# A change to a kernel

A Trainium2 kernel in Tile for eight cores. Each change is traced through the code before it is run; then its result is given, and at the end why.

## The inputs

From the reference program:

~~~python
kernel_name = 'mk_seq_postln_d1_jaxref_r4_2083a7'
~~~

The reference program's inputs, by name, type and shape, before any split over the cores:

~~~text
L0_attn_x: bfloat16 [8, 1024, 256]
L0_attn_ln_g: bfloat16 [256]
L0_attn_ln_b: bfloat16 [256]
L0_attn_w_qkv: bfloat16 [768, 256]
L0_attn_b_qkv: bfloat16 [768]
L0_attn_w_ent: bfloat16 [1, 256]
L0_attn_b_ent: bfloat16 [1]
L0_attn_w_out: bfloat16 [256, 256]
L0_attn_b_out: bfloat16 [256]
L0_ffn_w_gate: bfloat16 [704, 256]
L0_ffn_w_up: bfloat16 [704, 256]
L0_ffn_w_down: bfloat16 [256, 704]
~~~

## The kernel

This version passes the check below.

~~~python
import contextlib
import concourse.bass as bass
import concourse.tile as tile
from concourse import mybir
A = mybir.AluOpType
AF = mybir.ActivationFunctionType
X = mybir.AxisListType.X
F32 = mybir.dt.float32
F16 = mybir.dt.float16
BF = mybir.dt.bfloat16
U16 = mybir.dt.uint16
PSUM = bass.MemoryType.PSUM
P = 128
NT = 8
H = 256
NH = 16
I = 704
IS = I // 8
G = 4
WSLOT = 4 * IS + 6 * 32
SC = 16384.0
RND = 1.5 * 2.0**32
PB = {"s2": 3, "pv": 1}
def input_shard_spec():
    eight = ("core_a", "core_b", "hbm")
    return {
        "L0_attn_x": (eight, None, None),
        "L0_ffn_w_gate": (eight, None),
        "L0_ffn_w_up": (eight, None),
        "L0_ffn_w_down": (eight, None),
    }
def kernel(tc, ins, outs):
    nc = tc.nc
    V, S, T, Q, D = nc.vector, nc.scalar, nc.tensor, nc.gpsimd, nc.sync
    out = outs[0]
    x_d = ins["L0_attn_x"][0]
    wqkv_d = ins["L0_attn_w_qkv"]
    bqkv_d = ins["L0_attn_b_qkv"]
    world = [list(range(8))]
    with contextlib.ExitStack() as es:
        const = es.enter_context(tc.tile_pool(name="const", bufs=1))
        work = es.enter_context(tc.tile_pool(name="work", bufs=4))
        pw = es.enter_context(tc.tile_pool(name="pw", bufs=20))
        ps = es.enter_context(tc.tile_pool(name="ps", bufs=2, space=PSUM))
        def mm(dtype=F32, tag="s2"):
            if dtype == F32:
                return ps.tile([P, 512], F32, name=tag + "f", tag=tag, bufs=PB[tag])
            return ps.tile([P, 1024], dtype, name=tag + "h", tag=tag, bufs=PB[tag])
        def big():
            return ps.tile([P, 2, 512], F32, name="s1", tag="s1", bufs=2)
        warm = const.tile([P, 512], BF, name="warm")
        V.memset(warm[:], 0.0)
        def dummy(n):
            for _ in range(n):
                pt = mm(tag="s2")
                T.matmul(pt[:], warm[:, 0:128], warm[:], start=True, stop=True, skip_group_check=True)
        dummy(24)
        x_sb = const.tile([P, NT, H], BF, name="x_sb")
        xv = x_d.rearrange("(t p) h -> p t h", p=P)
        wq_sb = const.tile([P, 6, H], BF, name="wq_sb")
        wqv = wqkv_d.rearrange("(t p) h -> p t h", p=P)
        wo_sb = const.tile([P, 2, H], BF, name="wo_sb")
        wraw = const.tile([IS, 2, H], BF, name="wraw")
        draw = const.tile([32, I], BF, name="draw")
        D.dma_start(out=x_sb[:, 0:2, :], in_=xv[:, 0:2, :])
        S.dma_start(out=x_sb[:, 2:4, :], in_=xv[:, 2:4, :])
        Q.dma_start(out=wq_sb[:, 0:4, :], in_=wqv[:, 0:4, :])
        D.dma_start(out=x_sb[:, 4:6, :], in_=xv[:, 4:6, :])
        S.dma_start(out=x_sb[:, 6:8, :], in_=xv[:, 6:8, :])
        def colvec(name, src):
            b = const.tile([P, 2], BF, name=name + "_b")
            D.dma_start(out=b[:], in_=src.rearrange("(t p) -> p t", p=P))
            f = const.tile([P, 2], F32, name=name + "_f")
            Q.tensor_copy(f[:], b[:])
            return f
        g_sb = colvec("lng", ins["L0_attn_ln_g"][:])
        b_sb = colvec("lnb", ins["L0_attn_ln_b"][:])
        bqk_b = const.tile([P, 2, G], BF, name="bqk_b")
        V.memset(bqk_b[:], 0.0)
        for r in range(4):
            for s in range(2):
                src = bqkv_d[256 * s : 256 * s + 256].rearrange("(g r d) -> r d g", g=G, r=4)[r]
                D.dma_start(out=bqk_b[32 * r : 32 * r + 16, s, :], in_=src)
        went = const.tile([P, 2], BF, name="went")
        D.dma_start(out=went[:], in_=ins["L0_attn_w_ent"][0].rearrange("(t p) -> p t", p=P))
        bent = const.tile([1, 1], BF, name="bent")
        D.dma_start(out=bent[:], in_=ins["L0_attn_b_ent"][:].unsqueeze(0))
        bv = const.tile([1, H], BF, name="bv")
        D.dma_start(out=bv[:], in_=bqkv_d[512:768].unsqueeze(0))
        bo = const.tile([1, H], BF, name="bo")
        D.dma_start(out=bo[:], in_=ins["L0_attn_b_out"][:].unsqueeze(0))
        S.dma_start(out=wq_sb[:, 4:6, :], in_=wqv[:, 4:6, :])
        S.dma_start(out=wo_sb[:], in_=ins["L0_attn_w_out"].rearrange("(t p) h -> p t h", p=P))
        for s, nm in enumerate(("L0_ffn_w_gate", "L0_ffn_w_up")):
            D.dma_start(out=wraw[:, s, :], in_=ins[nm][:, :])
        D.dma_start(out=draw[:], in_=ins["L0_ffn_w_down"][:, :])
        ident_h = const.tile([P, P], F16, name="ident_h")
        ident_b = const.tile([P, P], BF, name="ident_b")
        ident_f = const.tile([P, P], F32, name="ident_f")
        Q.memset(ident_f[:], 0.0)
        Q.affine_select(out=ident_f[:], in_=ident_f[:], pattern=[[-1, P]], compare_op=A.not_equal, fill=1.0, base=0, channel_multiplier=1)
        V.tensor_copy(ident_b[:], ident_f[:])
        V.tensor_copy(ident_h[:], ident_f[:])
        ones = const.tile([1, 512], BF, name="ones")
        V.memset(ones[:], 1.0)
        nhalf = const.tile([P, 8], F32, name="nhalf")
        V.memset(nhalf[:], -0.5)
        wT = const.tile([P, 2, 2, 512], F16, name="wT")
        V.memset(wT[:], 0.0)
        v_sb = const.tile([P, NT, NH, 32], F16, name="v_sb")
        V.memset(v_sb[:], 0.0)
        V.memset(v_sb[:, :, :, 16:17], 1.0)
        mk = const.tile([P, 3, 4, P], BF, name="mk")
        Q.memset(mk[:, 0:2], -1e30)
        Q.memset(mk[:, 2], 0.0)
        Q.affine_select(out=mk[:, 0], in_=mk[:, 0], pattern=[[0, 4], [1, P]], compare_op=A.is_gt, fill=0.0, base=0, channel_multiplier=-1)
        Q.affine_select(out=mk[:, 1], in_=mk[:, 1], pattern=[[0, 4], [-1, P]], compare_op=A.is_gt, fill=0.0, base=0, channel_multiplier=1)
        def cover(dst, kind):
            T.matmul(dst, ident_b[:], mk[:, kind].rearrange("p a c -> p (a c)"), start=True, stop=False, skip_group_check=True)
        bqk = const.tile([P, 2, G], F32, name="bqk")
        Q.tensor_copy(bqk[:], bqk_b[:])
        onecol = const.tile([P, 1], F32, name="onecol")
        V.tensor_reduce(onecol[:], ident_f[:].rearrange("p (r j) -> p r j", r=4)[:, :, 16:17], mybir.AxisListType.XY, A.add)
        V.scalar_tensor_tensor(bqk[:, 1, :], onecol[:].to_broadcast([P, G]), 32.0, bqk[:, 1, :], A.mult, A.add)
        def stats(src, n):
            mv = work.tile([P, n, 2], F32, name="mv", tag=f"mv{n}", bufs=3)
            for t in range(n):
                st = work.tile([P, 6], F32, name="st", bufs=4)
                V.bn_stats(st[:], src(t))
                V.bn_aggr(mv[:, t, :], st[:])
            return mv
        def rstd_of(mv, n, eps):
            ve = work.tile([P, n], F32, name="ve", tag=f"ve{n}", bufs=3)
            V.tensor_scalar(ve[:], mv[:, :, 1], eps, None, A.add)
            rs = work.tile([P, n], F32, name="rs", tag=f"rs{n}", bufs=3)
            Q.tensor_tensor(rs[:], ve[:], nhalf[:, :n], A.pow)
            return rs
        def norm_on_act(dst, y):
            mv = stats(lambda t: y, 1)
            rs = rstd_of(mv, 1, 1e-5)
            nb = work.tile([P, 1], F32, name="nb", bufs=3)
            Q.tensor_scalar(nb[:], mv[:, 0, 0:1], rs[:, 0:1], -1.0, A.mult, A.mult)
            yield
            S.activation(dst, y, AF.Identity, scale=rs[:, 0:1], bias=nb[:, 0:1])
        def quant(dst, src, nb, mul_eng, out_eng, exact_ties=False, floor=1e-12, pfx="x", bufs=2, np_=P, lag=0):
            n = nb * 16
            b3 = lambda ap: ap.rearrange("p (b e) -> p b e", e=16)
            am = work.tile([P, nb], F32, name="am", tag=pfx + "am", bufs=bufs)[:np_]
            V.tensor_reduce(am, b3(src), X, A.max, apply_absolute_value=True)
            V.tensor_scalar(am, am, SC / 6.0, SC * floor, A.mult, A.max)
            ri = work.tile([P, nb], F32, name="ri", tag=pfx + "ri", bufs=bufs)[:np_]
            V.reciprocal(ri, am)
            v = work.tile([P, n], F16, name="v", tag=pfx + "v", bufs=bufs)[:np_]
            mul_eng.tensor_tensor(b3(v), b3(src), ri.unsqueeze(2).to_broadcast([np_, nb, 16]), A.mult)
            for _ in range(lag):
                yield
            u = v.bitcast(U16)
            if exact_ties:
                V.tensor_scalar(u, u, 255, None, A.add)
                V.tensor_scalar(u, u, 0xFE00, None, A.bitwise_and)
            else:
                V.tensor_scalar(u, u, RND, RND, A.add, A.subtract)
            out_eng.tensor_tensor(b3(dst), b3(v), am.unsqueeze(2).to_broadcast([np_, nb, 16]), A.mult)
            for _ in range(lag):
                yield
        wvT = const.tile([P, 2, H], F16, name="wvT")
        woT = const.tile([P, 2, H], F16, name="woT")
        for kt in range(2):
            pt = mm(BF)
            for t in range(4):
                T.transpose(pt[:, 128 * t : 128 * t + 128], wq_sb[:, t, 128 * kt : 128 * kt + 128], ident_b[:])
            for s in range(2):
                S.copy(
                    wT[:, kt, s, :].rearrange("p (g r j) -> p g r j", g=G, r=4)[:, :, :, 0:16],
                    pt[:, 256 * s : 256 * s + 256].rearrange("p (g r j) -> p g r j", g=G, r=4),
                )
        def vo_weights():
            for kt in range(2):
                pt = mm(BF)
                for t in range(2):
                    T.transpose(pt[:, 128 * t : 128 * t + 128], wq_sb[:, 4 + t, 128 * kt : 128 * kt + 128], ident_b[:])
                    T.transpose(pt[:, 256 + 128 * t : 384 + 128 * t], wo_sb[:, t, 128 * kt : 128 * kt + 128], ident_b[:])
                S.copy(wvT[:, kt, :], pt[:, 0:256])
                S.copy(woT[:, kt, :], pt[:, 256:512])
        xnT = const.tile([P, 2, NT * P], F16, name="xnT")
        qT = const.tile([P, G, NT * P], F16, name="qT")
        kT = const.tile([P, G, NT * P], F16, name="kT")
        def prep_qk(half):
            hs_ = slice(512 * half, 512 * half + 512)
            mv = stats(lambda t: x_sb[:, 4 * half + t, :], 4)
            rs = rstd_of(mv, 4, 1e-6)
            yield
            pb = big().bitcast(F16)
            ph = [pb[:, 0], pb[:, 1]]
            for tt in range(4):
                t = 4 * half + tt
                xh = work.tile([P, H], F16, name="xh", bufs=3)
                V.tensor_scalar(xh[:], x_sb[:, t, :], mv[:, tt, 0:1], rs[:, tt : tt + 1], A.subtract, A.mult)
                for kt in range(2):
                    T.transpose(ph[kt][:, 128 * tt : 128 * tt + 128], xh[:, 128 * kt : 128 * kt + 128], ident_h[:])
            yield
            for kt in range(2):
                V.tensor_scalar(xnT[:, kt, hs_], ph[kt][:, 0:512], g_sb[:, kt : kt + 1], b_sb[:, kt : kt + 1], A.mult, A.add)
            yield
            for g in range(G):
                pt = big()
                for s in range(2):
                    for kt in range(2):
                        T.matmul(pt[:, s, :], wT[:, kt, s, 128 * g : 128 * g + 128], xnT[:, kt, hs_], start=kt == 0, stop=kt == 1)
                if half == 0:
                    dummy(2)
                S.activation(qT[:, g, hs_], pt[:, 0, :], AF.Identity, bias=bqk[:, 0, g : g + 1])
                V.tensor_scalar(kT[:, g, hs_], pt[:, 1, :], bqk[:, 1, g : g + 1], None, A.add)
                yield
        gate = const.tile([P, NT], F32, name="gate")
        def prep_v(half):
            gs = slice(4 * half, 4 * half + 4)
            gp = mm()
            for t in range(4 * half, 4 * half + 4):
                for kt in range(2):
                    T.matmul(gp[:, t : t + 1], xnT[:, kt, 128 * t : 128 * t + 128], went[:, kt : kt + 1], start=kt == 0, stop=False)
                T.matmul(gp[:, t : t + 1], ones[:, 0:128], bent[:], start=False, stop=True)
            S.activation(gate[:, gs], gp[:, gs], AF.Tanh, scale=0.5)
            Q.tensor_scalar(gate[:, gs], gate[:, gs], 0.5, 0.5, A.mult, A.add)
            Q.tensor_scalar(gate[:, gs], gate[:, gs], 0.1, 2.0, A.max, A.min)
            yield
            for t in range(4 * half, 4 * half + 4):
                pt = mm()
                for kt in range(2):
                    T.matmul(pt[:, 0:H], xnT[:, kt, 128 * t : 128 * t + 128], wvT[:, kt, :], start=kt == 0, stop=False)
                T.matmul(pt[:, 0:H], ones[:, 0:128], bv[:], start=False, stop=True)
                S.activation(v_sb[:, t, :, 0:16], pt[:, 0:H].rearrange("p (h d) -> p h d", d=16), AF.Copy, scale=gate[:, t : t + 1])
                yield
        wmine = const.tile([P, WSLOT], BF, name="wmine")
        wall = const.tile([P, 8, WSLOT], BF, name="wall")
        def ffn_weights():
            wq = const.tile([IS, 2 * H], BF, name="wq")
            yield from quant(wq[:], wraw[:].rearrange("p s h -> p (s h)"), 32, Q, Q, exact_ties=True, pfx="w", bufs=1, np_=IS, lag=1)
            yield
            dq = const.tile([32, I], BF, name="dq")
            yield from quant(dq[:], draw[:], 44, Q, Q, exact_ties=True, pfx="h", bufs=2, np_=32, lag=1)
            Q.memset(wmine[64:P, 4 * IS + 160 : WSLOT], 0.0)
            yield
            pt = mm(BF)
            for kt in range(2):
                for s in range(2):
                    o = (2 * kt + s) * IS
                    T.transpose(pt[:, o : o + IS], wq[:, s * H + 128 * kt : s * H + 128 * kt + 128], ident_b[:IS, :IS])
            for j in range(6):
                w = min(128, I - 128 * j)
                T.transpose(pt[:w, 4 * IS + 32 * j : 4 * IS + 32 * j + 32], dq[:, 128 * j : 128 * j + w], ident_b[:32, :32])
            S.copy(wmine[:, 0 : 4 * IS + 160], pt[:, 0 : 4 * IS + 160])
            S.copy(wmine[:64, 4 * IS + 160 : WSLOT], pt[:64, 4 * IS + 160 : WSLOT])
            yield
            with tc.collective(replica_groups=world, shared_outs=[wall[:]], sems=1) as cw:
                (recv,) = cw.sems
                cw.remote_dma_broadcast_einops(wall[:], wmine[:], remote_sem=recv, repeat="R p f -> S p R f")
                cw.wait_inc(recv, 16, acquire=[wall[:]])
        def runs(i, u):
            if u == 0:
                for g in range(G):
                    yield g, i, 1, g
                return
            L, e = 4 * (u - 1), 4 * u
            while L < e:
                g, j = divmod(L, i)
                n = min(i - j, e - L)
                yield g, j, n, L - 4 * (u - 1)
                L += n
        def fill1(i):
            nb = i + 1
            qs = slice(P * i, P * i + P)
            bm = work.tile([P, 4, 4 * nb], F32, name="bm", tag="bm", bufs=2, padded_shape=[P, 4, 32])
            for u in range(nb):
                for r0 in (0, 2):
                    pt = big()
                    if u == 0:
                        for s in range(2):
                            cover(pt[:, s, :], 0)
                    prods = []
                    for g, j, n, z in runs(i, u):
                        for s in range(2):
                            w = slice(32 * (r0 + s), 32 * (r0 + s) + 32)
                            prods.append((pt[:, s, 128 * z : 128 * (z + n)], qT[w, g, qs], kT[w, g, 128 * j : 128 * (j + n)], u > 0))
                    yield prods
                    V.tensor_reduce(bm[:, r0 : r0 + 2, 4 * u : 4 * u + 4], pt[:].rearrange("p s (b c) -> p s b c", b=4), X, A.max, negate=True)
                    yield None
            nm = work.tile([P, NH], F32, name="nm", bufs=2)
            nv = nm[:].rearrange("p (g r) -> p r g", g=G)
            if i == 0:
                V.tensor_copy(nv, bm[:])
            else:
                V.tensor_reduce(nv, bm[:, :, 4:].rearrange("p r (g j) -> p r g j", g=G), X, A.min)
                V.tensor_tensor(nv, nv, bm[:, :, 0:4], A.min)
            nm_of[i] = nm
        def shift(i):
            qs = slice(P * i, P * i + P)
            pt = mm()
            T.transpose(pt[0:NH, 0:P], nm_of[i][:], ident_f[:])
            mT = work.tile([NH, P], F16, name="mT", bufs=2)
            S.activation(mT[:], pt[0:NH, 0:P], AF.Copy, scale=1.0 / 32.0)
            for g in range(G):
                D.dma_start(out=qT[16:P:32, g, qs], in_=mT[4 * g : 4 * g + 4, :])
        nm_of = {}
        po_of = {}
        def sums(i, u, pes):
            if u == 0:
                po_of[i] = ps.tile([P, G, P], F32, name="po", tag="pv", bufs=PB["pv"])
            po = po_of[i]
            for g, j, n, z in runs(i, u):
                for jj in range(n):
                    for r in range(4):
                        T.matmul(
                            po[32 * r : 32 * r + 32, g, :], v_sb[:, j + jj, 4 * g + r, :], pes[r][:, z + jj, :],
                            start=u == 0 and g == 0, stop=u == i, skip_group_check=True,
                        )
        def fill2(i, done):
            qs = slice(P * i, P * i + P)
            for u in range(i + 1):
                pes = {}
                for r0 in (2, 0):
                    st = [mm(), mm()]
                    pe = [pw.tile([P, 4, P], F16, name="pe", bufs=20) for _ in range(2)]
                    if u == 0:
                        for s in range(2):
                            cover(st[s][:], 1)
                    prods = []
                    for g, j, n, z in runs(i, u):
                        for jj in range(n):
                            c = slice(128 * (z + jj), 128 * (z + jj + 1))
                            for s in range(2):
                                w = slice(32 * (r0 + s), 32 * (r0 + s) + 32)
                                prods.append((st[s][:, c], kT[w, g, 128 * (j + jj) : 128 * (j + jj + 1)], qT[w, g, qs], u > 0))
                    yield prods
                    for s in range(2):
                        S.activation(pe[s][:].rearrange("p a b -> p (a b)"), st[s][:], AF.Exp, scale=2.5)
                        pes[r0 + s] = pe[s]
                    yield None
                done.append((i, u, pes))
        def post(i, cc_):
            last = i == order[-1]
            E = V if last else Q
            po = po_of[i]
            ou = work.tile([P, G, P], F16, name="ou")
            S.activation(ou[:], po[:], AF.Copy, scale=1.0 / 64.0)
            yield
            yield
            pt = mm(F16)
            for g in range(G):
                T.transpose(pt[:, 128 * g : 128 * g + 128], ou[:, g, :], ident_h[:])
            ph = pt[:, 0:512].rearrange("p (h j) -> p h j", j=32)
            rl = work.tile([P, NH], F32, name="rl")
            V.reciprocal(rl[:], ph[:, :, 16])
            on = work.tile([P, H], F16, name="on")
            V.tensor_tensor(on[:].rearrange("p (h d) -> p h d", d=16), ph[:, :, 0:16], rl[:].unsqueeze(2).to_broadcast([P, NH, 16]), A.mult)
            yield
            yield
            pt = mm(F16)
            for kt in range(2):
                T.transpose(pt[:, 128 * kt : 128 * kt + 128], on[:, 128 * kt : 128 * kt + 128], ident_h[:])
            oT = work.tile([P, H], F16, name="oT")
            S.copy(oT[:], pt[:, 0:H])
            yield
            yield
            pa = mm()
            for kt in range(2):
                T.matmul(pa[:, 0:H], oT[:, 128 * kt : 128 * kt + 128], woT[:, kt, :], start=kt == 0, stop=False)
            T.matmul(pa[:, 0:H], ones[:, 0:128], bo[:], start=False, stop=True)
            y = work.tile([P, H], F32, name="y")
            V.scalar_tensor_tensor(y[:], pa[:, 0:H], 0.1, x_sb[:, i, :], A.mult, A.add)
            x1 = work.tile([P, H], F32, name="x1")
            yield from norm_on_act(x1[:], y[:])
            yield
            xq = work.tile([P, H], BF, name="xq")
            yield from quant(xq[:], x1[:], 16, E, E, pfx="x", lag=1)
            yield
            pt = mm(BF)
            for kt in range(2):
                T.transpose(pt[:, 128 * kt : 128 * kt + 128], xq[:, 128 * kt : 128 * kt + 128], ident_b[:])
            xqT = work.tile([P, H], BF, name="xqT")
            S.copy(xqT[:], pt[:, 0:H])
            yield
            yield
            hs = work.tile([P, I], F32, name="hs")
            w = I // 2
            held = []
            for c in range(2):
                pg = big()
                for s in range(2):
                    for kt in range(2):
                        o = (2 * kt + s) * IS
                        T.matmul(
                            pg[:, s, 0:w].rearrange("p (r j) -> p r j", r=4), xqT[:, 128 * kt : 128 * kt + 128], wall[:, 4 * c : 4 * c + 4, o : o + IS],
                            start=kt == 0, stop=kt == 1,
                        )
                th = work.tile([P, I // 2], F32, name="th")
                S.activation(th[:], pg[:, 0, 0:w], AF.Tanh, scale=0.5)
                up = None
                if not last:
                    up = work.tile([P, I // 2], F32, name="up")
                    S.copy(up[:], pg[:, 1, 0:w])
                yield
                V.scalar_tensor_tensor(th[:], th[:], 1.0, pg[:, 0, 0:w], A.add, A.mult)
                if last:
                    V.tensor_tensor(hs[:, w * c : w * c + w], th[:], pg[:, 1, 0:w], A.mult)
                else:
                    Q.tensor_tensor(hs[:, w * c : w * c + w], th[:], up[:], A.mult)
            yield
            hq = work.tile([P, I], BF, name="hq")
            yield from quant(hq[:], hs[:], 44, E, E, floor=2e-12, pfx="h", lag=2)
            yield
            pt = mm(BF)
            for j in range(6):
                w = min(128, I - 128 * j)
                T.transpose(pt[:w, 128 * j : 128 * j + 128], hq[:, 128 * j : 128 * j + w], ident_b[:])
            hqT = work.tile([P, 6, P], BF, name="hqT")
            S.copy(hqT[:, 0:5, :], pt[:, 0:640].rearrange("p (j q) -> p j q", q=P))
            S.copy(hqT[0:64, 5, :], pt[0:64, 640:768])
            yield
            yield
            pf = mm()
            for j in range(6):
                w = min(128, I - 128 * j)
                o = 4 * IS + 32 * j
                T.matmul(pf[:, 0:H].rearrange("p (r c) -> p r c", r=8), hqT[:w, j, :], wall[:w, :, o : o + 32], start=j == 0, stop=j == 5)
            y2 = work.tile([P, H], F32, name="y2")
            V.scalar_tensor_tensor(y2[:], pf[:, 0:H], 0.5, x1[:], A.mult, A.add)
            yo = const.tile([P, H], BF, name=f"yo{i}")
            yield from norm_on_act(yo[:], y2[:])
            cc = ccs[0]
            cc.remote_dma_broadcast_einops(ev[i][:], yo[:], remote_sem=cc.sems[i], repeat="R p f -> S p R f")
            cc.wait_inc(cc.sems[i], 16, acquire=[ev[i][:]])
            D.dma_start(out=out.rearrange("b (t p) h -> t p b h", p=P)[i], in_=ev[i][:])
            yield
        def run(*gens):
            live = list(gens)
            while live:
                live = [g for g in live if next(g, StopIteration) is not StopIteration]
        def tick(f1, f2):
            a = next(f1, None) if f1 else None
            b = next(f2, None) if f2 else None
            for prods in (a, b):
                for dst, l, r, st in prods or ():
                    T.matmul(dst, l, r, start=st, stop=True, skip_group_check=True)
            for f, prods in ((f1, a), (f2, b)):
                if prods:
                    next(f)
            return a, b
        order = [1, 3, 5, 7, 6, 4, 2, 0]
        ev = [const.tile([P, 8, H], BF, name=f"ev{i}") for i in range(NT)]
        LEAD = 3
        steps = []
        end = 0
        for n, i in enumerate(order):
            k = 2 * (i + 1)
            steps += [(end + j + 0.5, 1, i) for j in range(k)]
            if n + 1 < NT:
                nx = order[n + 1]
                lo, hi = (end - LEAD if n else -1.5 * LEAD), end + k - LEAD
                m = 2 * (nx + 1)
                steps += [(lo + (hi - lo) * (j + 0.5) / m, 0, nx) for j in range(m)]
            end += k
        steps.sort()
        run(prep_qk(0))
        vo_weights()
        f1 = fill1(order[0])
        pv0 = prep_v(0)
        while tick(f1, None)[0]:
            next(pv0, None)
        run(pv0)
        shift(order[0])
        extra = [prep_qk(1), ffn_weights(), prep_v(1)]
        posts, done, later = [], [], []
        first, second = {}, {}
        def advance(gens):
            for g in list(gens):
                if next(g, StopIteration) is StopIteration:
                    gens.remove(g)
        def after(k, fn, *args):
            for _ in range(k):
                yield
            fn(*args)
        def attention(cc, steps):
            while steps:
                now = [steps.pop(0)]
                if steps and steps[0][1] != now[0][1]:
                    now.append(steps.pop(0))
                f = [None, None]
                for _, p, i in now:
                    table = (first, second)[p]
                    if i not in table:
                        table[i] = [fill2(i, done) if p else fill1(i), 2 * (i + 1)]
                    f[p] = table[i]
                tick(*[x and x[0] for x in f])
                for p in range(2):
                    if f[p]:
                        f[p][1] -= 1
                        if f[p][1] == 0:
                            next(f[p][0], None)
                            i = [e[2] for e in now if e[1] == p][0]
                            if p == 0:
                                later.append(after(1, shift, i))
                if len(done) and (len(done) > 1 or f[1] and f[1][1] % 2 == 1 or not f[1]):
                    i, u, pes = done.pop(0)
                    sums(i, u, pes)
                    if u == i:
                        posts.append(post(i, cc))
                if extra:
                    if next(extra[0], StopIteration) is StopIteration:
                        extra.pop(0)
                advance(later)
                advance(posts)
                if cc is None and not extra:
                    return
        ccs = []
        with tc.manual_schedule(engines={mybir.EngineType.PE, mybir.EngineType.DVE, mybir.EngineType.Activation}):
            attention(None, steps)
            with tc.collective(replica_groups=world, shared_outs=[e[:] for e in ev], sems=8) as cc:
                ccs.append(cc)
                attention(cc, steps)
                while done:
                    i, u, pes = done.pop(0)
                    sums(i, u, pes)
                    if u == i:
                        posts.append(post(i, cc))
                while posts:
                    advance(posts)
~~~

## The check

Each version is built for the chip and then run in the instruction-level simulator with its race detector on. The run must end, and the outputs must be finite and agree with the reference within bounds. A version can fail by a data race, a semaphore race, a deadlock, NaN or inf, wrong values, a read of memory that it has not written, or a refusal by the build. The simulator fills memory that was never written with NaN and refuses most reads of bytes that still belong to an earlier tile. Tile gives a tile its slot at its first write; tiles of one tag take their slots in the order in which the code first writes them, while other ready work may be reordered; a deadlock over slots is found when the kernel is built.

## Change 1, to the kernel above

~~~diff
--- before.py
+++ after.py
@@ -61,17 +61,16 @@
         wqv = wqkv_d.rearrange("(t p) h -> p t h", p=P)
         wo_sb = const.tile([P, 2, H], BF, name="wo_sb")
         wraw = const.tile([IS, 2, H], BF, name="wraw")
-        draw = const.tile([32, I], BF, name="draw")
+        draw = const.tile([P, 192], BF, name="draw")
         D.dma_start(out=x_sb[:, 0:2, :], in_=xv[:, 0:2, :])
-        S.dma_start(out=x_sb[:, 2:4, :], in_=xv[:, 2:4, :])
-        Q.dma_start(out=wq_sb[:, 0:4, :], in_=wqv[:, 0:4, :])
-        D.dma_start(out=x_sb[:, 4:6, :], in_=xv[:, 4:6, :])
-        S.dma_start(out=x_sb[:, 6:8, :], in_=xv[:, 6:8, :])
+        S.dma_start(out=wq_sb[:, 0:4, :], in_=wqv[:, 0:4, :])
+        D.dma_start(out=x_sb[:, 2:4, :], in_=xv[:, 2:4, :])
+        S.dma_start(out=x_sb[:, 4:8, :], in_=xv[:, 4:8, :])
         def colvec(name, src):
             b = const.tile([P, 2], BF, name=name + "_b")
             D.dma_start(out=b[:], in_=src.rearrange("(t p) -> p t", p=P))
             f = const.tile([P, 2], F32, name=name + "_f")
-            Q.tensor_copy(f[:], b[:])
+            S.copy(f[:], b[:])
             return f
         g_sb = colvec("lng", ins["L0_attn_ln_g"][:])
         b_sb = colvec("lnb", ins["L0_attn_ln_b"][:])
@@ -93,7 +92,10 @@
         S.dma_start(out=wo_sb[:], in_=ins["L0_attn_w_out"].rearrange("(t p) h -> p t h", p=P))
         for s, nm in enumerate(("L0_ffn_w_gate", "L0_ffn_w_up")):
             D.dma_start(out=wraw[:, s, :], in_=ins[nm][:, :])
-        D.dma_start(out=draw[:], in_=ins["L0_ffn_w_down"][:, :])
+        V.memset(draw[96:P, 128:192], 0.0)
+        for c in range(4):
+            n = min(192, I - 192 * c)
+            D.dma_start(out=draw[32 * c : 32 * c + 32, 0:n], in_=ins["L0_ffn_w_down"][:, 192 * c : 192 * c + n])
         ident_h = const.tile([P, P], F16, name="ident_h")
         ident_b = const.tile([P, P], BF, name="ident_b")
         ident_f = const.tile([P, P], F32, name="ident_f")
@@ -101,6 +103,10 @@
         Q.affine_select(out=ident_f[:], in_=ident_f[:], pattern=[[-1, P]], compare_op=A.not_equal, fill=1.0, base=0, channel_multiplier=1)
         V.tensor_copy(ident_b[:], ident_f[:])
         V.tensor_copy(ident_h[:], ident_f[:])
+        mk = const.tile([P, 2, 4, P], BF, name="mk")
+        V.memset(mk[:], -1e30)
+        Q.affine_select(out=mk[:, 0], in_=mk[:, 0], pattern=[[0, 4], [1, P]], compare_op=A.is_gt, fill=0.0, base=0, channel_multiplier=-1)
+        Q.affine_select(out=mk[:, 1], in_=mk[:, 1], pattern=[[0, 4], [-1, P]], compare_op=A.is_gt, fill=0.0, base=0, channel_multiplier=1)
         ones = const.tile([1, 512], BF, name="ones")
         V.memset(ones[:], 1.0)
         nhalf = const.tile([P, 8], F32, name="nhalf")
@@ -108,17 +114,10 @@
         wT = const.tile([P, 2, 2, 512], F16, name="wT")
         V.memset(wT[:], 0.0)
         v_sb = const.tile([P, NT, NH, 32], F16, name="v_sb")
-        V.memset(v_sb[:], 0.0)
-        V.memset(v_sb[:, :, :, 16:17], 1.0)
-        mk = const.tile([P, 3, 4, P], BF, name="mk")
-        Q.memset(mk[:, 0:2], -1e30)
-        Q.memset(mk[:, 2], 0.0)
-        Q.affine_select(out=mk[:, 0], in_=mk[:, 0], pattern=[[0, 4], [1, P]], compare_op=A.is_gt, fill=0.0, base=0, channel_multiplier=-1)
-        Q.affine_select(out=mk[:, 1], in_=mk[:, 1], pattern=[[0, 4], [-1, P]], compare_op=A.is_gt, fill=0.0, base=0, channel_multiplier=1)
         def cover(dst, kind):
             T.matmul(dst, ident_b[:], mk[:, kind].rearrange("p a c -> p (a c)"), start=True, stop=False, skip_group_check=True)
         bqk = const.tile([P, 2, G], F32, name="bqk")
-        Q.tensor_copy(bqk[:], bqk_b[:])
+        S.copy(bqk[:], bqk_b[:])
         onecol = const.tile([P, 1], F32, name="onecol")
         V.tensor_reduce(onecol[:], ident_f[:].rearrange("p (r j) -> p r j", r=4)[:, :, 16:17], mybir.AxisListType.XY, A.add)
         V.scalar_tensor_tensor(bqk[:, 1, :], onecol[:].to_broadcast([P, G]), 32.0, bqk[:, 1, :], A.mult, A.add)
@@ -135,6 +134,21 @@
             rs = work.tile([P, n], F32, name="rs", tag=f"rs{n}", bufs=3)
             Q.tensor_tensor(rs[:], ve[:], nhalf[:, :n], A.pow)
             return rs
+        def norm_by_sums(dst, y, tot):
+            nmu = work.tile([P, 1], F32, name="nmu", bufs=4)
+            Q.tensor_scalar(nmu[:], tot[:], -1.0 / H, None, A.mult)
+            yield
+            sq = work.tile([P, H], F32, name="sq", bufs=2)
+            ss = work.tile([P, 1], F32, name="ss", bufs=4)
+            S.activation(sq[:], y, AF.Square, bias=nmu[:], accum_out=ss[:])
+            ve = work.tile([P, 1], F32, name="ve1", bufs=3)
+            Q.tensor_scalar(ve[:], ss[:], 1.0 / H, 1e-5, A.mult, A.add)
+            rs = work.tile([P, 1], F32, name="rs1", bufs=3)
+            Q.tensor_tensor(rs[:], ve[:], nhalf[:, 0:1], A.pow)
+            nb = work.tile([P, 1], F32, name="nb", bufs=3)
+            Q.tensor_tensor(nb[:], nmu[:], rs[:], A.mult)
+            yield
+            S.activation(dst, y, AF.Identity, scale=rs[:, 0:1], bias=nb[:, 0:1])
         def norm_on_act(dst, y):
             mv = stats(lambda t: y, 1)
             rs = rstd_of(mv, 1, 1e-5)
@@ -182,41 +196,64 @@
                     T.transpose(pt[:, 256 + 128 * t : 384 + 128 * t], wo_sb[:, t, 128 * kt : 128 * kt + 128], ident_b[:])
                 S.copy(wvT[:, kt, :], pt[:, 0:256])
                 S.copy(woT[:, kt, :], pt[:, 256:512])
+                yield
         xnT = const.tile([P, 2, NT * P], F16, name="xnT")
         qT = const.tile([P, G, NT * P], F16, name="qT")
         kT = const.tile([P, G, NT * P], F16, name="kT")
-        def prep_qk(half):
-            hs_ = slice(512 * half, 512 * half + 512)
-            mv = stats(lambda t: x_sb[:, 4 * half + t, :], 4)
-            rs = rstd_of(mv, 4, 1e-6)
-            yield
+        def prep_qk(t0, nt, early):
+            n = nt * P
+            hs_ = slice(P * t0, P * t0 + n)
+            mv = stats(lambda t: x_sb[:, t0 + t, :], nt)
+            rs = rstd_of(mv, nt, 1e-6)
+            if early:
+                V.memset(v_sb[:], 0.0)
+                V.memset(v_sb[:, :, :, 16:17], 1.0)
+            else:
+                nb = work.tile([P, nt], F32, name="nbx", tag=f"nbx{nt}", bufs=1)
+                Q.tensor_tensor(nb[:], mv[:, :, 0], rs[:], A.mult)
+                Q.tensor_scalar(nb[:], nb[:], -1.0, None, A.mult)
+            yield
+            xhs = []
+            for t in range(nt):
+                xh = work.tile([P, H], F16, name="xh", bufs=4)
+                if early:
+                    V.tensor_scalar(xh[:], x_sb[:, t0 + t, :], mv[:, t, 0:1], rs[:, t : t + 1], A.subtract, A.mult)
+                else:
+                    Q.tensor_scalar(xh[:], x_sb[:, t0 + t, :], rs[:, t : t + 1], nb[:, t : t + 1], A.mult, A.add)
+                xhs.append(xh)
+            if not early:
+                yield
             pb = big().bitcast(F16)
-            ph = [pb[:, 0], pb[:, 1]]
-            for tt in range(4):
-                t = 4 * half + tt
-                xh = work.tile([P, H], F16, name="xh", bufs=3)
-                V.tensor_scalar(xh[:], x_sb[:, t, :], mv[:, tt, 0:1], rs[:, tt : tt + 1], A.subtract, A.mult)
+            for t in range(nt):
                 for kt in range(2):
-                    T.transpose(ph[kt][:, 128 * tt : 128 * tt + 128], xh[:, 128 * kt : 128 * kt + 128], ident_h[:])
-            yield
-            for kt in range(2):
-                V.tensor_scalar(xnT[:, kt, hs_], ph[kt][:, 0:512], g_sb[:, kt : kt + 1], b_sb[:, kt : kt + 1], A.mult, A.add)
-            yield
-            for g in range(G):
+                    T.transpose(pb[:, kt, 128 * t : 128 * t + 128], xhs[t][:, 128 * kt : 128 * kt + 128], ident_h[:])
+            V.tensor_scalar(xnT[:, 0, hs_], pb[:, 0, 0:n], g_sb[:, 0:1], b_sb[:, 0:1], A.mult, A.add)
+            S.activation(xnT[:, 1, hs_], pb[:, 1, 0:n], AF.Identity, scale=g_sb[:, 1:2], bias=b_sb[:, 1:2])
+            yield
+            yield
+            for g0 in range(0, G, 4 // nt):
                 pt = big()
-                for s in range(2):
-                    for kt in range(2):
-                        T.matmul(pt[:, s, :], wT[:, kt, s, 128 * g : 128 * g + 128], xnT[:, kt, hs_], start=kt == 0, stop=kt == 1)
-                if half == 0:
-                    dummy(2)
-                S.activation(qT[:, g, hs_], pt[:, 0, :], AF.Identity, bias=bqk[:, 0, g : g + 1])
-                V.tensor_scalar(kT[:, g, hs_], pt[:, 1, :], bqk[:, 1, g : g + 1], None, A.add)
+                gs = range(g0, g0 + 4 // nt)
+                for z, g in enumerate(gs):
+                    for s in range(2):
+                        for kt in range(2):
+                            T.matmul(
+                                pt[:, s, n * z : n * z + n], wT[:, kt, s, 128 * g : 128 * g + 128], xnT[:, kt, hs_], start=kt == 0, stop=kt == 1, skip_group_check=True
+                            )
+                if early:
+                    dummy(1)
+                for z, g in enumerate(gs):
+                    S.activation(qT[:, g, hs_], pt[:, 0, n * z : n * z + n], AF.Identity, bias=bqk[:, 0, g : g + 1])
+                    if early:
+                        V.tensor_scalar(kT[:, g, hs_], pt[:, 1, n * z : n * z + n], bqk[:, 1, g : g + 1], None, A.add)
+                    else:
+                        S.activation(kT[:, g, hs_], pt[:, 1, n * z : n * z + n], AF.Identity, bias=bqk[:, 1, g : g + 1])
                 yield
         gate = const.tile([P, NT], F32, name="gate")
-        def prep_v(half):
-            gs = slice(4 * half, 4 * half + 4)
+        def prep_v(t0, nt):
+            gs = slice(t0, t0 + nt)
             gp = mm()
-            for t in range(4 * half, 4 * half + 4):
+            for t in range(t0, t0 + nt):
                 for kt in range(2):
                     T.matmul(gp[:, t : t + 1], xnT[:, kt, 128 * t : 128 * t + 128], went[:, kt : kt + 1], start=kt == 0, stop=False)
                 T.matmul(gp[:, t : t + 1], ones[:, 0:128], bent[:], start=False, stop=True)
@@ -224,21 +261,22 @@
             Q.tensor_scalar(gate[:, gs], gate[:, gs], 0.5, 0.5, A.mult, A.add)
             Q.tensor_scalar(gate[:, gs], gate[:, gs], 0.1, 2.0, A.max, A.min)
             yield
-            for t in range(4 * half, 4 * half + 4):
+            for t in range(t0, t0 + nt):
                 pt = mm()
                 for kt in range(2):
                     T.matmul(pt[:, 0:H], xnT[:, kt, 128 * t : 128 * t + 128], wvT[:, kt, :], start=kt == 0, stop=False)
                 T.matmul(pt[:, 0:H], ones[:, 0:128], bv[:], start=False, stop=True)
                 S.activation(v_sb[:, t, :, 0:16], pt[:, 0:H].rearrange("p (h d) -> p h d", d=16), AF.Copy, scale=gate[:, t : t + 1])
-                yield
+                if t % 2:
+                    yield
         wmine = const.tile([P, WSLOT], BF, name="wmine")
         wall = const.tile([P, 8, WSLOT], BF, name="wall")
         def ffn_weights():
             wq = const.tile([IS, 2 * H], BF, name="wq")
             yield from quant(wq[:], wraw[:].rearrange("p s h -> p (s h)"), 32, Q, Q, exact_ties=True, pfx="w", bufs=1, np_=IS, lag=1)
             yield
-            dq = const.tile([32, I], BF, name="dq")
-            yield from quant(dq[:], draw[:], 44, Q, Q, exact_ties=True, pfx="h", bufs=2, np_=32, lag=1)
+            dq = const.tile([P, 192], BF, name="dq")
+            yield from quant(dq[:], draw[:], 12, Q, Q, exact_ties=True, pfx="d", bufs=1, lag=1)
             Q.memset(wmine[64:P, 4 * IS + 160 : WSLOT], 0.0)
             yield
             pt = mm(BF)
@@ -246,9 +284,10 @@
                 for s in range(2):
                     o = (2 * kt + s) * IS
                     T.transpose(pt[:, o : o + IS], wq[:, s * H + 128 * kt : s * H + 128 * kt + 128], ident_b[:IS, :IS])
-            for j in range(6):
-                w = min(128, I - 128 * j)
-                T.transpose(pt[:w, 4 * IS + 32 * j : 4 * IS + 32 * j + 32], dq[:, 128 * j : 128 * j + w], ident_b[:32, :32])
+            for c in range(4):
+                for k in range(0, min(192, I - 192 * c), 64):
+                    j, p0 = divmod(192 * c + k, 128)
+                    T.transpose(pt[p0 : p0 + 64, 4 * IS + 32 * j : 4 * IS + 32 * j + 32], dq[32 * c : 32 * c + 32, k : k + 64], ident_b[32 * c : 32 * c + 32, 32 * c : 32 * c + 32])
             S.copy(wmine[:, 0 : 4 * IS + 160], pt[:, 0 : 4 * IS + 160])
             S.copy(wmine[:64, 4 * IS + 160 : WSLOT], pt[:64, 4 * IS + 160 : WSLOT])
             yield
@@ -338,7 +377,8 @@
                     yield None
                 done.append((i, u, pes))
         def post(i, cc_):
-            last = i == order[-1]
+            late = i in order[LATE:]
+            last = i in order[-2:]
             E = V if last else Q
             po = po_of[i]
             ou = work.tile([P, G, P], F16, name="ou")
@@ -367,9 +407,14 @@
                 T.matmul(pa[:, 0:H], oT[:, 128 * kt : 128 * kt + 128], woT[:, kt, :], start=kt == 0, stop=False)
             T.matmul(pa[:, 0:H], ones[:, 0:128], bo[:], start=False, stop=True)
             y = work.tile([P, H], F32, name="y")
-            V.scalar_tensor_tensor(y[:], pa[:, 0:H], 0.1, x_sb[:, i, :], A.mult, A.add)
             x1 = work.tile([P, H], F32, name="x1")
-            yield from norm_on_act(x1[:], y[:])
+            if late:
+                V.scalar_tensor_tensor(y[:], pa[:, 0:H], 0.1, x_sb[:, i, :], A.mult, A.add)
+                yield from norm_on_act(x1[:], y[:])
+            else:
+                tot = work.tile([P, 1], F32, name="tot")
+                V.scalar_tensor_tensor(y[:], pa[:, 0:H], 0.1, x_sb[:, i, :], A.mult, A.add, accum_out=tot[:])
+                yield from norm_by_sums(x1[:], y[:], tot)
             yield
             xq = work.tile([P, H], BF, name="xq")
             yield from quant(xq[:], x1[:], 16, E, E, pfx="x", lag=1)
@@ -424,9 +469,14 @@
                 o = 4 * IS + 32 * j
                 T.matmul(pf[:, 0:H].rearrange("p (r c) -> p r c", r=8), hqT[:w, j, :], wall[:w, :, o : o + 32], start=j == 0, stop=j == 5)
             y2 = work.tile([P, H], F32, name="y2")
-            V.scalar_tensor_tensor(y2[:], pf[:, 0:H], 0.5, x1[:], A.mult, A.add)
             yo = const.tile([P, H], BF, name=f"yo{i}")
-            yield from norm_on_act(yo[:], y2[:])
+            if late:
+                V.scalar_tensor_tensor(y2[:], pf[:, 0:H], 0.5, x1[:], A.mult, A.add)
+                yield from norm_on_act(yo[:], y2[:])
+            else:
+                tot = work.tile([P, 1], F32, name="tot")
+                V.scalar_tensor_tensor(y2[:], pf[:, 0:H], 0.5, x1[:], A.mult, A.add, accum_out=tot[:])
+                yield from norm_by_sums(yo[:], y2[:], tot)
             cc = ccs[0]
             cc.remote_dma_broadcast_einops(ev[i][:], yo[:], remote_sem=cc.sems[i], repeat="R p f -> S p R f")
             cc.wait_inc(cc.sems[i], 16, acquire=[ev[i][:]])
@@ -446,7 +496,8 @@
                 if prods:
                     next(f)
             return a, b
-        order = [1, 3, 5, 7, 6, 4, 2, 0]
+        order = [1, 3, 5, 7, 6, 2, 0, 4]
+        LATE = 5
         ev = [const.tile([P, 8, H], BF, name=f"ev{i}") for i in range(NT)]
         LEAD = 3
         steps = []
@@ -461,15 +512,14 @@
                 steps += [(lo + (hi - lo) * (j + 0.5) / m, 0, nx) for j in range(m)]
             end += k
         steps.sort()
-        run(prep_qk(0))
-        vo_weights()
-        f1 = fill1(order[0])
-        pv0 = prep_v(0)
-        while tick(f1, None)[0]:
-            next(pv0, None)
-        run(pv0)
-        shift(order[0])
-        extra = [prep_qk(1), ffn_weights(), prep_v(1)]
+        extra = {
+            "qk2": prep_qk(2, 2, False), "vo": vo_weights(), "v0": prep_v(0, 2), "v2": prep_v(2, 2),
+            "qk4": prep_qk(4, 4, False), "v4": prep_v(4, 4), "ffn": ffn_weights(),
+        }
+        def need(*names):
+            for name in names:
+                if name in extra:
+                    run(extra.pop(name))
         posts, done, later = [], [], []
         first, second = {}, {}
         def advance(gens):
@@ -489,6 +539,10 @@
                 for _, p, i in now:
                     table = (first, second)[p]
                     if i not in table:
+                        if p == 0 and i >= 2:
+                            need("qk2")
+                        if p == 0 and i >= 4:
+                            need("qk4")
                         table[i] = [fill2(i, done) if p else fill1(i), 2 * (i + 1)]
                     f[p] = table[i]
                 tick(*[x and x[0] for x in f])
@@ -502,18 +556,33 @@
                                 later.append(after(1, shift, i))
                 if len(done) and (len(done) > 1 or f[1] and f[1][1] % 2 == 1 or not f[1]):
                     i, u, pes = done.pop(0)
+                    need("vo", "v0")
+                    if i >= 2:
+                        need("v2")
+                    if i >= 4:
+                        need("v4")
                     sums(i, u, pes)
                     if u == i:
                         posts.append(post(i, cc))
-                if extra:
-                    if next(extra[0], StopIteration) is StopIteration:
-                        extra.pop(0)
+                for _ in range(2):
+                    if extra:
+                        name = next(iter(extra))
+                        if next(extra[name], StopIteration) is StopIteration:
+                            extra.pop(name)
                 advance(later)
                 advance(posts)
                 if cc is None and not extra:
                     return
         ccs = []
         with tc.manual_schedule(engines={mybir.EngineType.PE, mybir.EngineType.DVE, mybir.EngineType.Activation}):
+            run(prep_qk(0, 2, True))
+            k = 2 * (order[0] + 1)
+            lead = fill1(order[0])
+            for _ in range(k):
+                tick(lead, None)
+                next(extra["qk2"], None)
+            next(lead, None)
+            later.append(after(1, shift, order[0]))
             attention(None, steps)
             with tc.collective(replica_groups=world, shared_outs=[e[:] for e in ev], sems=8) as cc:
                 ccs.append(cc)
~~~

### Trace

1. The diff in order.
   - Loads: `draw` becomes `[P, 192]`, four DMAs to partitions 32c, with a memset of `draw[96:P, 128:192]`. The `x_sb` and `wq_sb` loads are regrouped. `colvec` and `bqk` copies go to Scalar.
   - `mk` loses kind 2 and moves up. The `v_sb` memsets move into `prep_qk`.
   - New `norm_by_sums`: tags `nmu`, `sq`, `ss`, `ve1`, `rs1`, `nb`.
   - `vo_weights` becomes a generator; `prep_qk(t0, nt, early)` and `prep_v(t0, nt)` are parametrised.
   - `ffn_weights`: `dq` is `[P, 192]`, quant tags `d`, and the transposes of `dq` come from four partition groups into one `mm(BF)` tile.
   - `post`: `late`, `last` and `tot`.
   - `order`, the `extra` dict, `need`, and the lead loop inside `manual_schedule`.

2. `draw` coverage. c=0,1,2 load 192 columns; c=3 loads 704-576=128 into partitions 96-127. The memset fills exactly columns 128:192 there, so the reduce over `[P, 192]` reads only written bytes. 192 is a multiple of 16, so quant blocks stay the original blocks. A zero block gives `am = SC*floor`, a finite reciprocal and zero values.

3. Constants. `cover` is called with kinds 0 and 1 only, both kept. Is `v_sb` zeroed before `prep_v` writes it? The memsets sit in the early `prep_qk`, which runs before every `prep_v`, and column 16 is set after the zero fill. Closed.

4. `prep_qk` shapes. nt=2: n=256, g0=0 and 2, two groups at columns 0:256 and 256:512 of each bank; each kt pair finishes before the next `start` clears the bank's bits. nt=4: one g per tile, n=512. `pb` bitcast to F16 is `[P, 2, 1024]`, at most 512 columns used. Vector reads bank `pb[:, 0]` and Scalar `pb[:, 1]`, different banks. GpSimd's new `xh` work touches SBUF only.

5. Lead loop and extras. `fill1(1)` has 2·2·2=8 yields, two per tick, so four ticks, and the extra `next(lead, None)` makes `nm_of[1]`. It needs tiles 0 and 1, done by `prep_qk(0, 2, True)`. The first step in `attention` is `fill1(3)`, where `need("qk2")` finishes the remainder. `shift(1)` is emitted in iteration 2, and `fill2(1)` first runs around iteration 7. `fill1(5)` starts around iteration 9 and calls `need("qk4")`. `sums` demands `vo`, `v0`, then `v2`, `v4`. Every producer precedes its reader.

6. Is `wall` written before `post(1)` reads it, now that `ffn` is last? After `qk2` there are about 30 generator calls at two per iteration, so `ffn` ends near iteration 14. `post(1)` is appended near iteration 13 and reads `wall` about 14 calls later. This closes.

7. Slots under manual order. `fill1`'s `big()` is consumed within its tick; `prep_qk` consumes each `big()` before yielding. Only `post` carries `pg` across a yield, and the extras are gone by then. For order 6, 2, 0, 4 the closest posts are 2 and 0, at least two iterations apart; a `pg` is consumed one call later, and the two-slot `hv` tile is released two calls later. `x1` is live about 18 calls; with starts near 0, 14, 20, 22, 32, at most four are alive, against `bufs=4`. No cycle is seen.

8. `norm_by_sums`. nmu=-sum/256; Square with bias nmu accumulates the squared deviations; /256 + 1e-5, power -0.5; nb=nmu·rs. This is the old formula, provided `accum_out` on `scalar_tensor_tensor` sums the results; the Trainium skill does not say which operator the builder picks there. For Scalar, the page on activation tables states that the accumulator adds along the free dimension. Shared tags `ve1`, `rs1`, `nb` keep shape and 3 buffers.

9. New transposes: `T.transpose(pt[p0 : p0 + 64, ...], dq[32 * c : 32 * c + 32, k : k + 64], ident_b[32 * c ...])`. Run:
   - c=0: offsets 0, 64, 128 give (j0,p0=0), (j0,64), (j1,0).
   - c=1: 192, 256, 320 give (j1,64), (j2,0), (j2,64).
   - c=2: 384, 448, 512 give (j3,0), (j3,64), (j4,0).
   - c=3: 576, 640 give (j4,64), (j5,0).

   All eleven 64-row blocks are covered, and the last has rows 0:64 only. The identity's diagonal block is right, and starts 0/32/64/96 and 0/64 are legal tile positions.

10. Which bank? `mm(BF)` is `[P, 1024]` of 2 bytes, 2 KiB: one bank. The contraction is 32 rows at partition 32c, so c names four different row tiles, all writing that bank. (j0,64) from row tile 0 and (j1,64) from row tile 1 write quadrants 2 and 3 of it, one instruction apart; (j1,0) and (j2,0) do the same in quadrants 0 and 1. Does something order these? TensorE starts and ends in order, yet the Trainium skill's TensorE page says instructions on distinct row groups run concurrently, starts about 4 ns apart. Its PSUM page says different row tiles may not access one PSUM bank at the same time and that software must order them. Both are on PE, and queue order is not enough across row tiles.

11. Could a dependency separate them? They write disjoint columns, no other engine reads until the two `S.copy` lines, and no instruction of another shape stands between c=0 and c=1. The old version had all `dq` in partitions 0-31, one row tile. `fill1` and `fill2` put each 32-row group in a bank of its own (`pt[:, s]`, `st[s]`). So this is the first place where two row tiles share a bank with nothing between, and it repeats at c=1/2 and c=2/3.

12. Weighing. Data flow, indices, slots and the statistics close, apart from the accumulator operator in step 8. The `dq` transposes are unordered writes by different row tiles to one PSUM bank and quadrant, present on every schedule because PE order is manual there. The forecast is a PSUM bank conflict among TensorE writes, reported as a race; the remaining doubt is whether the instruction timing brings the writes together.

Verdict before the run: it fails with a data race (chance of passing: 40 in 100).

### Result

The version failed with a data race.

~~~text
concourse.bass_interp.WorkerRaceCondition: Worker process crashed during simulation: 1 (exit code 1), 2 (exit code 1), 3 (exit code 1), 4 (exit code 1), 5 (exit code 1), 6 (exit code 1), 7 (exit code 1), 8 (exit code 1)
Worker 1 raised bass_rust.PsumBankConflict: PSUM bank conflict (core 0): PE WRITE(s2h_826) and the earlier PE WRITE(s2h_826) both use PSUM bank 1, partitions 64-95, and nothing orders them: the earlier instruction is PE instruction #702 and engine PE is only synchronized with PE instructions through #634. PSUM collision: two Tensor Engine matmuls from different row tiles (stationary operands at SBUF partitions 0 and 32, tiling mode 32x64) write the same PSUM bank quadrant (partitions 64-127 and 64-127) without ordering. The PE array runs different row tiles of one tiling mode concurrently; on  [cut]
Prior Instruction I-832 :  PE Matmult out=[dt.bfloat16@s2h_826_set+65888:[[1024, 64], [1, 32]]] in=[dt.bfloat16@ident_b_201_set:[[128, 32], [1, 32]], dt.bfloat16@dq_768_set+64:[[192, 32], [1, 64]]] start_tensor_calc=True stop_tensor_calc=True is_transpose=True tile_size=(32, 64) tile_position=(0, 64) ldweights=False  layer=timed_kernel
Current Instruction I-834 :  PE Matmult out=[dt.bfloat16@s2h_826_set+65920:[[1024, 64], [1, 32]]] in=[dt.bfloat16@ident_b_201_set+4128:[[128, 32], [1, 32]], dt.bfloat16@dq_768_set+6144:[[192, 32], [1, 64]]] start_tensor_calc=True stop_tensor_calc=True is_transpose=True tile_size=(32, 64) tile_position=(32, 64) ldweights=False  layer=timed_kernel
Prior Instruction Traceback:
File "kernel.py", line 586, in kernel
attention(None, steps)
File "kernel.py", line 570, in attention
if next(extra[name], StopIteration) is StopIteration:
File "kernel.py", line 290, in ffn_weights
T.transpose(pt[p0 : p0 + 64, 4 * IS + 32 * j : 
~~~

## Trying a fix

Steps 10 and 11 found it: I-832 reads `dq` in row tile 0, I-834 in row tile 32, and both write bank 1 of `s2h_826`. The transposes must share one row tile; reading all 128 partitions of `dq` achieves that without extra banks.

~~~diff
--- before.py
+++ after.py
@@ -285,10 +285,16 @@
                     o = (2 * kt + s) * IS
                     T.transpose(pt[:, o : o + IS], wq[:, s * H + 128 * kt : s * H + 128 * kt + 128], ident_b[:IS, :IS])
-            for c in range(4):
-                for k in range(0, min(192, I - 192 * c), 64):
-                    j, p0 = divmod(192 * c + k, 128)
-                    T.transpose(pt[p0 : p0 + 64, 4 * IS + 32 * j : 4 * IS + 32 * j + 32], dq[32 * c : 32 * c + 32, k : k + 64], ident_b[32 * c : 32 * c + 32, 32 * c : 32 * c + 32])
-            S.copy(wmine[:, 0 : 4 * IS + 160], pt[:, 0 : 4 * IS + 160])
-            S.copy(wmine[:64, 4 * IS + 160 : WSLOT], pt[:64, 4 * IS + 160 : WSLOT])
+            o = 4 * IS
+            T.transpose(pt[:, o : o + 128], dq[:, 0:128], ident_b[:])
+            T.transpose(pt[:, o + 128 : o + 256], dq[:, 64:192], ident_b[:])
+            T.transpose(pt[0:64, o + 256 : o + 384], dq[:, 128:192], ident_b[:])
+            T.transpose(pt[64:P, o + 256 : o + 384], dq[:, 0:64], ident_b[:])
+            pd = pt[:, o : o + 384].rearrange("p (r a q c) -> p r a q c", r=3, a=2, q=2)
+            wd = wmine[:, o:WSLOT].rearrange("p (a m c) -> p a m c", a=2, m=3)
+            S.copy(wmine[:, 0:o], pt[:, 0:o])
+            S.copy(wd[:, :, 0, :], pd[:, 0, :, 0, :])
+            S.copy(wd[:, :, 2, :], pd[:, 1, :, 1, :])
+            S.copy(wd[0:64, :, 1, :], pd[0:64, 2, :, 0, :])
+            S.copy(wd[64:P, :, 1, :], pd[64:P, 2, :, 1, :])
             yield
             with tc.collective(replica_groups=world, shared_outs=[wall[:]], sems=1) as cw:
~~~

Every transpose now starts at partition 0 and contracts 128 rows of `dq`, so no second row tile writes the bank. The tile uses 736 of 1024 columns and no further slot. The copies pick blocks j = 0, 3, then 2, 5, then the halves of 1, 4; the zeroed columns of `draw` fill block 5's upper half. Risks are an index slip and a fault hidden behind the race, such as the accumulator of step 8. Chance of passing: 80 in 100.

The patched version passed the check.

The run confirms the cure: full-height `dq` transposes share one row tile, with no order added; it was not run on a chip. "The transposes must share one row tile" is too strong: separate banks or a wait would also do. The cost is three more `S.copy` calls. The copy into `wd[:, :, 2, :]` also writes block 5's upper half, so the `Q.memset` of `wmine[64:P, ...]` is now redundant. No other printed place needs mending.

## Why change 1 failed

The deciding rule is on the Trainium skill's PSUM page: different row tiles may not access one PSUM bank at the same time, and software must order them. In the passing kernel `dq` was `[32, I]`, so every `dq` transpose used row tile 0. The hazard is real on a chip: the page measured error 1004, or silently wrong sums, for such TensorE writes. This bf16 transpose case on a chip: not run.

The trace in hindsight. The forecast was right. Step 10 decided it and named the very pair reported; step 11 found nothing that orders them. Two counts in step 7 are off, without effect. It says "`x1` is live about 18 calls". From its writing to the `y2` line there are 1+2+1+2+2+1+4+1+2 = 16 yields, so with the starts listed fewer than four are alive at once. The starts 20, 22 and 32 are also off, since they count `fill2` steps alone: the ten `fill1(4)` steps are squeezed in among the six of `fill2(2)`, which then take twelve iterations, so the starts are near 0, 14, 26, 28 and 38, and still at most three `x1` tiles are alive. Step 12's doubt, "whether the instruction timing brings the writes together", is settled: the report rests on missing order. The `accum_out` operator of step 8 stayed a guess; the patched version keeps those lines and met the bounds.

To carry over. When operands are repacked so that TensorE contracts over 32-row or 64-row groups at different start partitions, check that transposes or matmuls from different row groups of one tiling mode never write one PSUM bank and quadrant unordered; PE queue order does not suffice.
